# A change to a kernel

A Trainium2 kernel in raw Bass. Each change is traced through the code before it is run; then its result is given, and at the end why.

## The inputs

From the reference program:

~~~python
kernel_name = 'mk_vit_tower_d1_tok_img768_r4_26435b'
~~~

The reference program's inputs, by name, type and shape:

~~~text
x: float32 [16, 3, 96, 96]
L0_tok_W: float32 [768, 192]
L0_tok_b: float32 [192]
L0_tok_positions: float32 [1, 192, 14, 14]
L0_tok_cls_embedding: float32 [1, 1, 192]
L0_attn_w_qkv: float32 [576, 192]
L0_attn_w_proj: float32 [192, 192]
L0_attn_b_proj: float32 [192]
L0_ffn_router_w: float32 [16, 192]
L0_ffn_router_b: float32 [16]
L0_ffn_corr_bias: float32 [16]
L0_ffn_gWg: float32 [16, 192, 96]
L0_ffn_gbg: float32 [16, 96]
L0_ffn_gWu: float32 [16, 192, 96]
L0_ffn_gbu: float32 [16, 96]
L0_ffn_gWd: float32 [16, 96, 192]
L0_ffn_gbd: float32 [16, 192]
L0_ffn_sWg: float32 [192, 192]
L0_ffn_sbg: float32 [192]
L0_ffn_sWu: float32 [192, 192]
L0_ffn_sbu: float32 [192]
L0_ffn_sWd: float32 [192, 192]
L0_ffn_sbd: float32 [192]
~~~

## The kernel

This version passes the check below. Parts that the changes do not touch are left out, as marked.

~~~python
import numpy as np
import concourse.bass as bass
from concourse import mybir
from contextlib import ExitStack
IMAGES, CHANNELS, SIDE, PATCH = 16, 3, 96, 16
GRID = SIDE // PATCH
POS_SIDE = 14
D = 192
TOK = GRID * GRID + 1
T = IMAGES * TOK
TILES = [(t, min(128, T - t)) for t in range(0, T, 128)]
NT = len(TILES)
PATCH_K = CHANNELS * PATCH * PATCH // 128
HEAD, HALF_D = 16, D // 2
SLOT = 64
EVEN = TOK + 1
HALF_T = T // 2
HALF_I = IMAGES // 2
PAIRS = IMAGES // 2
EXPERTS, GROUPS, INNER = 16, 4, 96
PER_GROUP = EXPERTS // GROUPS
TOP_GROUPS, TOP_K, SCALE = 2, 4, 2.5
ROUTED, SHARED = EXPERTS * INNER, 2 * INNER
HID = ROUTED + SHARED
BLOCKS = [(a, min(128, SHARED - a)) for a in range(0, SHARED, 128)]
SHARED_MB = len(BLOCKS)
BLOCKS += [(a, 128) for a in range(SHARED, HID, 128)]
MB = len(BLOCKS)
PARTS = [(0, 2 * 128), (2 * 128, T - 2 * 128)]
PART_MAX = max(n for _, n in PARTS)
EARLY = 5
UNITS = [(m, j) for j in range(2) for m in range(EARLY)] + [(m, j) for m in range(EARLY, MB) for j in range(2)]
NU = len(UNITS)
LN_EPS, L1_EPS, SUM_EPS = 1e-5, 1e-12, 1e-20
XW = 3 * D + EXPERTS
XW_SPLITS = [(0, 2 * D), (2 * D, D + EXPERTS)]
CROWS = 2 * EXPERTS + 1
PAD, TAKEN = -3e38, 3e38
def rows_of(m):
    return BLOCKS[m][1]
_at = 0
COLS = {}
for _name, _n in (("token_is_patch", NT), ("b", D), ("base", NT * D), ("ident", 128), ("blocks", D), ("b_proj", D), ("w_proj", 2 * D), ("router_b", 1), ("corr", EXPERTS),
                  ("before", GROUPS * GROUPS), ("after", GROUPS * GROUPS), ("gate_b", MB), ("up_b", MB)):
    COLS[_name] = (_at, _at + _n)
    _at += _n
BASE_COLS = COLS["base"][0] + 2 * D
FIRST_COLS = COLS["blocks"][0]
SMALL_COLS = _at
CHUNK = 2
CHUNKS = MB // CHUNK
RAW_SLOTS = 3
ROUTE_AT, LAG = 12, 2
WEIGHED = [u for u in range(NU) if UNITS[u][0] < SHARED_MB] + [u for u in range(NU) if UNITS[u][0] >= SHARED_MB]
N_SHARED_UNITS = 2 * SHARED_MB
FIRST_OF, LAST_OF = ([WEIGHED.index(UNITS.index((m, j))) for m in range(MB)] for j in range(2))
BY_POOL = list(range(6, 13))
SCORES_AT, CHOOSE_AT = 7, 10
SPLIT_AHEAD = 4
FIRST_SPLITS = 6
SPLIT_AT = {0: 6, 2: 7}
SPLIT_AT.update({2 * m - SPLIT_AHEAD: m for m in range(8, MB)})
DOWN_SPLITS = 4
def by_vector(u):
    return u + 1 - sum(p <= u for p in BY_POOL)
def steps():
    at, step, w = [], 0, 0
    while w < NU:
        now = []
        while w < NU and len(now) < 2 and WEIGHED[w] <= step - LAG and (w < N_SHARED_UNITS or step >= ROUTE_AT):
            now.append(w)
            w += 1
        at.append(now)
        step += 1
    when = {w: s for s, now in enumerate(at) for w in now}
    down = {}
    for m in range(MB):
        for tiles, w in (((0, 1), FIRST_OF[m]), ((2, 3, 4), LAST_OF[m])) if m == MB - 1 else ((range(NT), LAST_OF[m]),):
            down.setdefault(max(when[w] + 2, ROUTE_AT + m), []).append((m, list(tiles)))
    return at, down
WEIGH_AT, DOWN_AT = steps()
STEPS = max(DOWN_AT) + 1
WEIGH_AT += [[]] * (STEPS - len(WEIGH_AT))
WARMING = 7
MOE_SLOTS = 8
T_SLOTS, S_SLOTS, H_SLOTS, BLOCK_SLOTS = 12, 2, 3, 3
def tower(nc, patches, patch_w_in, small, x_w, moe_w, down_w, down_b, spread, out):
    dt = mybir.dt
    f32, f32r = dt.float32, dt.float32r
    ALU = mybir.AluOpType
    ACT = mybir.ActivationFunctionType
    AX = mybir.AxisListType
    with ExitStack() as ctx:
        def sb(name, shape, t=f32):
            return ctx.enter_context(nc.sbuf_tensor(name, shape, t))
        def sem(name):
            return ctx.enter_context(nc.semaphore(name))
        patch_sb = sb("patch_sb", [128, PATCH_K * (T + D)])
        small_sb = sb("small_sb", [128, SMALL_COLS])
        xw_raw = sb("xw_raw", [128, 2, XW])
        moe_raw = sb("moe_raw", [128, RAW_SLOTS, CHUNK * 512])
        down_raw = patch_sb[:, 0:MB * D].rearrange("p (m d) -> p m d", d=D)
        down_b_raw = sb("down_b_raw", [CROWS, D])
        spread_raw = patch_sb[0:CROWS, MB * D:MB * D + ROUTED]
        xw_hi = sb("xw_hi", [128, 2, XW], f32r)
        xw_lo = sb("xw_lo", [128, 2, XW], f32r)
        moe_hi = sb("moe_hi", [128, MOE_SLOTS, 512], f32r)
        moe_lo = sb("moe_lo", [128, MOE_SLOTS, 512], f32r)
        down_hi = sb("down_hi", [128, MB, D], f32r)
        down_lo = sb("down_lo", [128, MB, D], f32r)
        down_b_hi = sb("down_b_hi", [CROWS, D], f32r)
        down_b_lo = sb("down_b_lo", [CROWS, D], f32r)
        spread_sb = sb("spread_sb", [CROWS, ROUTED], f32r)
        h_tok = sb("h_tok", [128, NT, D])
        h2_tok = sb("h2_tok", [128, NT, D])
        stats = sb("stats", [128, 2, 6])
        mean_var = sb("mean_var", [128, 2 * NT, 2])
        root = sb("root", [128, 2 * NT, 6])
        normed = sb("normed", [128, 3, D])
        split_tok = sb("split_tok", [128, 3, 2 * D], f32r)
        out_tok = sb("out_tok", [128, 2, D])
        x1T = sb("x1T", [128, 3, IMAGES, SLOT], f32r)
        x2T = x1T[:, :, :, :].rearrange("p i m t -> p i (m t)")[:, :, 0:T]
        sums = sb("sums", [HALF_D, 2, 2, 2, HALF_I])
        scale_qk = sb("scale_qk", [HALF_D, 2, 2, HALF_I])
        kv_tok = sb("kv_tok", [128, 4, 2 * D])
        wide = sb("wide", [128, max(IMAGES * D + 2 * T, T_SLOTS * PART_MAX)])
        kv_blocks = wide[0:HALF_D, 0:IMAGES * D].rearrange("p (i d) -> p i d", d=D)
        qT = wide[0:HALF_D, IMAGES * D:IMAGES * D + 2 * T].rearrange("p (m t) -> p m t", t=T)
        idle = wide[:, 0:64].bitcast(dt.bfloat16)
        prod = wide[:, 0:T_SLOTS * PART_MAX].rearrange("p (s t) -> p s t", t=PART_MAX)
        attn_hi = sb("attn_hi", [HALF_D, 2, T], f32r)
        attn_lo = sb("attn_lo", [HALF_D, 2, T], f32r)
        w_proj_hi = sb("w_proj_hi", [HALF_D, 2, D], f32r)
        w_proj_lo = sb("w_proj_lo", [HALF_D, 2, D], f32r)
        scoresT = sb("scoresT", [EXPERTS, T])
        scores = sb("scores", [128, NT, EXPERTS])
        choice = sb("choice", [128, NT, EXPERTS])
        pair_sums = sb("pair_sums", [128, NT * GROUPS, 6])
        group_s = sb("group_s", [128, NT, GROUPS])
        beaten = sb("beaten", [128, 2, NT, GROUPS * GROUPS])
        rank = sb("rank", [128, NT, GROUPS])
        masked = sb("masked", [128, NT, EXPERTS + TOP_K])
        top8 = sb("top8", [128, NT, 8])
        taken8 = sb("taken8", [128, NT, 8])
        marked = sb("marked", [128, NT, EXPERTS + TOP_K])
        weight = sb("weight", [128, NT, EXPERTS])
        w_sum = sb("w_sum", [128, 3, NT])
        combine = sb("combine", [128, NT, EXPERTS])
        combine_split = sb("combine_split", [128, NT, CROWS], f32r)
        combineT = sb("combineT", [CROWS, T], f32r)
        sig_g = sb("sig_g", [128, S_SLOTS, PART_MAX])
        up_b = sb("up_b", [128, 2, PART_MAX])
        hid = xw_raw[:, :, :].rearrange("p i n -> p (i n)")[:, 0:H_SLOTS * PART_MAX].rearrange("p (s t) -> p s t", t=PART_MAX)
        hid_hi = sb("hid_hi", [128, BLOCK_SLOTS, T], f32r)
        hid_lo = sb("hid_lo", [128, BLOCK_SLOTS, T], f32r)
        ps = ctx.enter_context(nc.psum_tensor("ps", [128, 8, 512], f32))
        def col(name):
            a, b = COLS[name]
            return small_sb[:, a:b]
        ident = col("ident")
        base = col("base").rearrange("p (t d) -> p t d", d=D)
        patch_w = patch_sb[:, PATCH_K * T:PATCH_K * (T + D)].rearrange("p (k d) -> p k d", d=D)
        w_proj = col("w_proj").rearrange("p (m d) -> p m d", d=D)
        split_f = split_tok[:, :, :].bitcast(f32)
        combine_split_f = combine_split[:, :, :].bitcast(f32)
        s_patch_0 = [sem(f"s_patch_0_{i}") for i in range(2)]
        s_patch = [sem(f"s_patch{t}") for t in range(NT)]
        s_patch_w = [sem(f"s_patch_w{i}") for i in range(2)]
        s_first, s_second, s_small = sem("s_first"), sem("s_second"), sem("s_small")
        s_xw, s_consts = sem("s_xw"), sem("s_consts")
        s_idle = sem("s_idle")
        s_moe_in = [sem(f"s_moe_in{i}") for i in range(RAW_SLOTS)]
        s_down_in = sem("s_down_in")
        s_moe_hi, s_moe_lo = sem("s_moe_hi"), sem("s_moe_lo")
        s_xw_hi, s_xw_lo = sem("s_xw_hi"), sem("s_xw_lo")
        s_down_hi, s_down_lo = sem("s_down_hi"), sem("s_down_lo")
        s_spread = sem("s_spread")
        s_zero = sem("s_zero")
        s_base = sem("s_base")
        s_embed = sem("s_embed")
        s_var = sem("s_var")
        s_root = sem("s_root")
        s_normed = sem("s_normed")
        s_tok_hi, s_tok_lo = sem("s_tok_hi"), sem("s_tok_lo")
        s_turned = sem("s_turned")
        s_xT = sem("s_xT")
        s_k, s_q = sem("s_k"), sem("s_q")
        s_qk_summed, s_q_copied, s_scale, s_qT = sem("s_qk_summed"), sem("s_q_copied"), sem("s_scale"), sem("s_qT")
        s_w_proj_hi, s_w_proj_lo = sem("s_w_proj_hi"), sem("s_w_proj_lo")
        s_kv, s_kv_tok = sem("s_kv"), sem("s_kv_tok")
        s_outer, s_blocks = sem("s_outer"), sem("s_blocks")
# ... lines 193 to 206 left out
        s_stored = [sem(f"s_stored{i}") for i in range(2)]
        s_dve, s_pool = sem("s_dve"), sem("s_pool")
        block = ctx.enter_context(nc.Block())
        @block.sync
        def _(sp):
            def load_small(a, b, sem_):
                sp.dma_start(small_sb[:, a:b], small[:, a:b]).then_inc(sem_, 16)
            def load_patches(t):
                a, n = TILES[t]
                sp.dma_start(patch_sb[:, PATCH_K * a:PATCH_K * (a + n)],
                             patches[:, PATCH_K * a:PATCH_K * (a + n)]).then_inc(s_patch[t], 16)
            def load_first_patches(i):
                n = PATCH_K // 2 * TILES[0][1]
                sp.dma_start(patch_sb[:, n * i:n * (i + 1)], patches[:, n * i:n * (i + 1)]).then_inc(s_patch_0[i], 16)
            half_w = PATCH_K * D // 2
            def load_patch_w(i):
                sp.dma_start(patch_sb[:, PATCH_K * T + half_w * i:PATCH_K * T + half_w * (i + 1)],
                             patch_w_in[:, half_w * i:half_w * (i + 1)]).then_inc(s_patch_w[i], 16)
            load_patch_w(0)
            load_first_patches(0)
            load_patch_w(1)
            load_first_patches(1)
            load_small(0, BASE_COLS, s_first)
            load_patches(1)
            load_patches(2)
            load_small(BASE_COLS, FIRST_COLS, s_second)
            load_patches(3)
            sp.dma_start(xw_raw[:, :, :], x_w).then_inc(s_xw, 16)
            load_patches(4)
            load_small(FIRST_COLS, SMALL_COLS, s_small)
            for c in range(CHUNKS):
                if c >= RAW_SLOTS:
                    sp.wait_ge(s_moe_hi, CHUNK * (c - RAW_SLOTS + 1))
                    sp.wait_ge(s_moe_lo, CHUNK * (c - RAW_SLOTS + 1))
                a = 512 * CHUNK * c
                sp.dma_start(moe_raw[:, c % RAW_SLOTS, :], moe_w[:, a:a + 512 * CHUNK]).then_inc(s_moe_in[c % RAW_SLOTS], 16)
                if c == RAW_SLOTS - 1:
                    sp.dma_start(down_b_raw[:, :], down_b).then_inc(s_consts, 16)
                    sp.wait_ge(s_embed, NT)
                    sp.dma_start(spread_raw, spread).then_inc(s_consts, 16)
                    sp.dma_start(down_raw, down_w).then_inc(s_down_in, 16)
            for t, (a, n) in enumerate(TILES):
                sp.wait_ge(s_out_tok, t + 1)
                sp.dma_start(out[a:a + n, :], out_tok[0:n, t % 2, :]).then_inc(s_stored[t % 2], 16)
            for i in range(2):
                sp.wait_ge(s_stored[i], 16 * len(range(i, NT, 2)))
# ... lines 253 to 255 left out
        def _(pe):
            def product(o, hi, lo, x, tokens_are_weights=False):
                terms = ((hi[0], 0), (lo[0], 0), (hi[0], 2), (hi[1], 1), (lo[1], 1))
                for i, (w, part) in enumerate(terms):
                    a, b = (x(part), w) if tokens_are_weights else (w, x(part))
                    last = pe.matmul(o, a, b, start=(i == 0), stop=(i == len(terms) - 1))
                return last
            def x_weights(a, b):
                return [xw_hi[:, i, a:b] for i in range(2)], [xw_lo[:, i, a:b] for i in range(2)]
            def embed(t):
                a, n = TILES[t]
                if t >= 1:
                    pe.wait_ge(s_patch[t], 16)
# ... lines 269 to 278 left out
            def turn(t):
                a, n = TILES[t % NT]
                if t == 0:
                    pe.wait_ge(s_second, 16)
# ... lines 283 to 292 left out
            def qk(j):
                pe.wait_ge(s_xT, 3 if j == 0 else NT)
                if j == 0:
                    pe.wait_ge(s_xw_hi, 1)
                    pe.wait_ge(s_xw_lo, 2)
                    pe.wait_ge(s_zero, 1)
                else:
                    pe.wait_ge(s_qk_summed, 4)
# ... lines 301 to 307 left out
            def kv(p):
                if p == 0:
                    pe.wait_ge(s_xw_hi, 2)
                    pe.wait_ge(s_xw_lo, 4)
                    pe.wait_ge(s_h, NT)
                if p == 4:
                    pe.wait_ge(s_xT, NT)
                if p >= 2:
                    pe.wait_ge(s_kv_tok, p - 1)
                product(ps[:, p % 2, 0:2 * D], *x_weights(D, 3 * D),
                        lambda i: x1T[:, i, 2 * p:2 * p + 2, :].rearrange("p m t -> p (m t)"), True).then_inc(s_kv, 1)
# ... lines 319 to 348 left out
            def project(t):
                a, n = TILES[t]
                half = 1 if a + n <= HALF_T else 2
                pe.wait_ge(s_attn_hi, 2 * half)
# ... lines 353 to 365 left out
            def router(j):
                a, n = PARTS[j]
                pe.wait_ge(s_xT, NT + 2 if j == 0 else 2 * NT)
                pe.wait_ge(s_attn_lo, 4)
                product(ps[0:EXPERTS, 7 if j == 0 else 4, 0:n], *x_weights(3 * D, XW),
                        lambda i: x2T[:, i, a:a + n]).then_inc(s_logits, 1)
            def turn_scores():
                pe.wait_ge(s_scoresT, 2)
                for t, (a, n) in enumerate(TILES):
                    last = pe.transpose(ps[0:n, 5, EXPERTS * t:EXPERTS * (t + 1)], scoresT[:, a:a + n],
                                        ident[0:EXPERTS, 0:EXPERTS])
                last.then_inc(s_scores_ps, 1)
            def hidden(u, at, bank, done):
                m, j = UNITS[u]
                a, n = PARTS[j]
                r = rows_of(m)
                at *= r
                hi, lo = moe_hi[:, m % MOE_SLOTS, :], moe_lo[:, m % MOE_SLOTS, :]
                product(ps[0:r, bank + u % 2, 0:n],
                        [hi[:, at:at + r], hi[:, at + r:at + 2 * r]], [lo[:, at:at + r], lo[:, at + r:at + 2 * r]],
                        lambda i: x2T[:, i, a:a + n]).then_inc(done, 1)
# ... lines 387 to 399 left out
            def up(u):
                if u >= 2:
                    if u - 2 in BY_POOL:
                        pe.wait_ge(s_up_copied, BY_POOL.index(u - 2) + 1)
                    else:
                        pe.wait_ge(s_prod, by_vector(u - 2))
                hidden(u, 2, 2, s_up)
            def spread_combine(w):
                m, j = UNITS[WEIGHED[w]]
                if m < SHARED_MB:
                    return
                a, n = PARTS[j]
                pe.wait_ge(s_hid, w)
                c = BLOCKS[m][0] - SHARED
                pe.matmul(ps[:, 7, 0:n], spread_sb[:, c:c + 128], combineT[:, a:a + n],
                          start=True, stop=True).then_inc(s_spread_ps, 1)
            def turn_combine():
                pe.wait_ge(s_combine, 1)
                for t, (a, n) in enumerate(TILES):
                    bank, c = (7, 128 * t) if t < 4 else (6, 0)
                    last = pe.transpose(ps[0:CROWS, bank, c:c + n], combine_split_f[0:n, t, :], ident[0:n, 0:n])
                last.then_inc(s_combine_ps, 1)
            def gather(t):
                return ps[0:TILES[t][1], 4 + t // 2, D * (t % 2):D * (t % 2 + 1)]
            def down_bias():
                pe.wait_ge(s_combineT, 2)
                pe.wait_ge(s_down_hi, 1 + DOWN_SPLITS)
                pe.wait_ge(s_down_lo, 1 + DOWN_SPLITS)
                for t, (a, n) in enumerate(TILES):
                    for i, w in enumerate((down_b_hi, down_b_lo)):
                        pe.matmul(gather(t), combineT[:, a:a + n], w[:, :], start=(i == 0 and t % 2 == 0), stop=False,
                                  skip_group_check=True)
            def down(m, tiles):
                r = rows_of(m)
                upto = LAST_OF[m] if TILES[tiles[-1]][0] >= PARTS[1][0] else FIRST_OF[m]
                pe.wait_ge(s_hid_hi, upto + 1)
                pe.wait_ge(s_hid_lo, upto + 1)
                for t in tiles:
                    a, n = TILES[t]
                    for i, (x, w) in enumerate(((hid_hi, down_hi), (hid_hi, down_lo), (hid_lo, down_hi))):
                        last = pe.matmul(gather(t), x[0:r, m % BLOCK_SLOTS, a:a + n], w[0:r, m, :], start=False,
                                         stop=(m == MB - 1 and i == 2), skip_group_check=True)
                    if m == MB - 1:
                        last.then_inc(s_down, 1)
                if m < MB - 1:
                    last.then_inc(s_block_down, 1)
            pe.wait_ge(s_idle, 1)
            for _ in range(WARMING):
                pe.matmul(ps[:, 7, :], idle, idle.unsqueeze(1).broadcast_to([128, 4, 128]), start=True, stop=True)
            embed(0)
            embed(1)
            embed(2)
            embed(3)
            turn(0)
            embed(4)
            turn(1)
            turn(2)
            qk(0)
            kv(0)
            turn(3)
            kv(1)
            turn(4)
            kv(2)
            outer(0)
            qk(1)
            outer(1)
            kv(3)
            outer(2)
            outer(3)
            kv(4)
            attend(0, 0)
            kv(5)
            outer(4)
            attend(0, 1)
            kv(6)
            kv(7)
            outer(5)
            project(0)
            outer(6)
            project(1)
            outer(7)
            attend(1, 0)
            attend(1, 1)
            turn(5)
            project(2)
            turn(6)
            project(3)
            project(4)
            for step in range(STEPS):
                if step == 2:
                    router(0)
                    turn(7)
                if step == 3:
                    turn(8)
                if step == 4:
                    turn(9)
                if step == 5:
                    router(1)
                if step == 6:
                    turn_scores()
                if step == ROUTE_AT:
                    turn_combine()
                    down_bias()
                    pe.wait_ge(s_spread, 1)
                weigh_now = WEIGH_AT[step]
                for w in weigh_now[:1]:
                    spread_combine(w)
                if step < NU:
                    gate(step)
                for w in weigh_now[1:]:
                    spread_combine(w)
                if step < NU:
                    up(step)
                for m, tiles in DOWN_AT.get(step, []):
                    down(m, tiles)
        @block.scalar
        def _(act):
            def root_of(t):
                n = TILES[t % NT][1]
                act.wait_ge(s_var, t + 1)
                act.activation(root[0:n, t, 1:2], root[0:n, t, 0:1], ACT.Sqrt).then_inc(s_root, 1)
            def high_of(t):
                n = TILES[t % NT][1]
                act.wait_ge(s_normed, t + 1)
                if t >= 3:
                    act.wait_ge(s_turned, t - 2)
                act.activation(split_tok[0:n, t % 3, 0:D], normed[0:n, t % 3, :], ACT.Copy).then_inc(s_tok_hi, 1)
            def take_xT(t):
                a, n = TILES[t % NT]
                act.wait_ge(s_turned, t + 1)
                turned = ps[:, turn_bank[t], 0:384].rearrange("p (i t) -> p i t", i=3)
                if t >= NT:
                    last = act.activation(x2T[:, :, a:a + n], turned[:, :, 0:n], ACT.Copy)
                else:
                    first, end = -(-a // TOK), (a + n) // TOK
                    k = first * TOK - a
                    w = (end - first) * TOK
                    if k:
                        act.activation(x1T[:, :, first - 1, TOK - k:TOK], turned[:, :, 0:k], ACT.Copy)
                    for i in range(3):
                        last = act.activation(x1T[:, i, first:end, 0:TOK],
                                              turned[:, i, k:k + w].rearrange("p (m t) -> p m t", t=TOK), ACT.Copy)
                    if k + w < n:
                        last = act.activation(x1T[:, :, end, 0:n - k - w], turned[:, :, k + w:n], ACT.Copy)
                last.then_inc(s_xT, 1)
            def split_moe(m):
                c = m // CHUNK
                w = 4 * rows_of(m)
                act.wait_ge(s_moe_in[c % RAW_SLOTS], 16 * (c // RAW_SLOTS + 1))
                if m >= MOE_SLOTS:
                    act.wait_ge(s_up, 1 + max(u for u in range(NU) if UNITS[u][0] == m - MOE_SLOTS))
                act.activation(moe_hi[:, m % MOE_SLOTS, 0:w], moe_raw[:, c % RAW_SLOTS, 512 * (m % CHUNK):512 * (m % CHUNK) + w],
                               ACT.Copy).then_inc(s_moe_hi, 1)
            def copy_q(j):
                for m in range(2):
                    act.wait_ge(s_q, 2 * j + m + 1)
                    act.wait_ge(s_qk_summed, 4 * j + m + 3)
                    act.activation(qT[:, m, HALF_T * j:HALF_T * (j + 1)].rearrange("p (i t) -> p i t", t=TOK),
                                   ps[0:HALF_D, 6 + m, 0:HALF_I * EVEN].rearrange("p (i t) -> p i t", t=EVEN)[:, :, 0:TOK],
                                   ACT.Copy).then_inc(s_q_copied, 1)
            def copy_kv(p):
                act.wait_ge(s_kv, p + 1)
                if p >= 4:
                    act.wait_ge(s_outer, p - 3)
                act.activation(kv_tok[:, p % 4, :], ps[:, p % 2, 0:2 * D], ACT.Copy).then_inc(s_kv_tok, 1)
            def high_attn(j, m):
                act.wait_ge(s_attn, 2 * j + m + 1)
                act.activation(attn_hi[:, m, HALF_T * j:HALF_T * (j + 1)], ps[0:HALF_D, 6 + m, 0:HALF_T],
                               ACT.Copy).then_inc(s_attn_hi, 1)
            def split_down(i):
                a, n = MB * i // DOWN_SPLITS, MB * (i + 1) // DOWN_SPLITS
                act.activation(down_hi[:, a:n, :], down_raw[:, a:n, :], ACT.Copy).then_inc(s_down_hi, 1)
            for t in range(NT):
                root_of(t)
                if t >= 1:
                    high_of(t - 1)
                if t == 2:
                    act.wait_ge(s_xw, 16)
                    for c, n in XW_SPLITS:
                        act.activation(xw_hi[:, :, c:c + n], xw_raw[:, :, c:c + n], ACT.Copy).then_inc(s_xw_hi, 1)
                if t >= 2:
                    take_xT(t - 2)
            high_of(4)
            copy_q(0)
            copy_kv(0)
            take_xT(3)
            copy_kv(1)
            take_xT(4)
            copy_kv(2)
            copy_q(1)
            act.wait_ge(s_small, 16)
            act.activation(w_proj_hi[:, :, :], w_proj[0:HALF_D, :, :], ACT.Copy).then_inc(s_w_proj_hi, 1)
            split_moe(0)
            copy_kv(3)
            split_moe(1)
            copy_kv(4)
            split_moe(2)
            split_moe(3)
            high_attn(0, 0)
            copy_kv(5)
            split_moe(4)
            high_attn(0, 1)
            copy_kv(6)
            split_moe(5)
            copy_kv(7)
            act.wait_ge(s_consts, 32)
            act.activation(down_b_hi[:, :], down_b_raw[:, :], ACT.Copy).then_inc(s_down_hi, 1)
            act.wait_ge(s_down_in, 16)
            split_down(0)
            split_down(1)
            root_of(5)
            act.activation(spread_sb[:, :], spread_raw, ACT.Copy).then_inc(s_spread, 1)
            root_of(6)
            high_of(5)
            high_attn(1, 0)
            high_attn(1, 1)
            high_of(6)
            take_xT(5)
            take_xT(6)
            root_of(7)
            split_down(2)
            root_of(8)
            high_of(7)
            split_down(3)
            root_of(9)
            high_of(8)
            def sigmoid(u):
                m, j = UNITS[u]
                n, r = PARTS[j][1], rows_of(m)
                act.wait_ge(s_gate, u + 1)
                if u >= S_SLOTS:
                    act.wait_ge(s_gated, u - S_SLOTS + 1)
                act.activation(sig_g[0:r, u % S_SLOTS, 0:n], ps[0:r, u % 2, 0:n], ACT.Sigmoid,
                               bias=col("gate_b")[0:r, m:m + 1]).then_inc(s_sig, 1)
            def scores_of(j):
                a, n = PARTS[j]
                act.wait_ge(s_logits, j + 1)
                act.activation(scoresT[:, a:a + n], ps[0:EXPERTS, 7 if j == 0 else 4, 0:n], ACT.Sigmoid,
                               bias=col("router_b")[0:EXPERTS, :]).then_inc(s_scoresT, 1)
            def high_hid(w):
                m, j = UNITS[WEIGHED[w]]
                (a, n), r = PARTS[j], rows_of(m)
                act.wait_ge(s_hid, w + 1)
                if m >= BLOCK_SLOTS:
                    act.wait_ge(s_block_down, m - BLOCK_SLOTS + 1)
                act.activation(hid_hi[0:r, m % BLOCK_SLOTS, a:a + n], hid[0:r, w % H_SLOTS, 0:n],
                               ACT.Copy).then_inc(s_hid_hi, 1)
            def copy_up(u):
                m, j = UNITS[u]
                n, r, i = PARTS[j][1], rows_of(m), BY_POOL.index(u)
                act.wait_ge(s_up, u + 1)
                if i >= 2:
                    act.wait_ge(s_prod_pool, i - 1)
                act.activation(up_b[0:r, i % 2, 0:n], ps[0:r, 2 + u % 2, 0:n], ACT.Identity,
                               bias=col("up_b")[0:r, m:m + 1]).then_inc(s_up_copied, 1)
            for step in range(STEPS):
                if step < NU:
                    sigmoid(step)
                    if step in BY_POOL:
                        copy_up(step)
                if step == 0:
                    high_of(9)
                if step == 1:
                    scores_of(0)
                    take_xT(7)
                if step == 2:
                    take_xT(8)
                if step == 3:
                    take_xT(9)
                if step == 4:
                    scores_of(1)
                if step >= 1:
                    for w in WEIGH_AT[step - 1]:
                        high_hid(w)
                if step in SPLIT_AT:
                    split_moe(SPLIT_AT[step])
            for w in WEIGH_AT[STEPS - 1]:
                high_hid(w)
        @block.gpsimd
        def _(pool):
            def low(o, x, hi, done):
                pool.tensor_tensor(o, x, hi.bitcast(f32), ALU.subtract).then_inc(done, 1)
            def split_moe(m):
                c = m // CHUNK
                w = 4 * rows_of(m)
                pool.wait_ge(s_moe_hi, m + 1)
                low(moe_lo[:, m % MOE_SLOTS, 0:w], moe_raw[:, c % RAW_SLOTS, 512 * (m % CHUNK):512 * (m % CHUNK) + w],
                    moe_hi[:, m % MOE_SLOTS, 0:w], s_moe_lo)
            def low_tok(t):
                n = TILES[t % NT][1]
                pool.wait_ge(s_tok_hi, t + 1)
                pool.tensor_tensor(split_tok[0:n, t % 3, D:D + 64], normed[0:n, t % 3, 128:D],
                                   split_f[0:n, t % 3, 128:D], ALU.subtract)
                pool.tensor_tensor(split_tok[0:n, t % 3, D + 64:2 * D], normed[0:n, t % 3, 0:128],
                                   split_f[0:n, t % 3, 0:128], ALU.subtract).then_inc(s_tok_lo, 1)
            def low_down(i):
                a, n = MB * i // DOWN_SPLITS, MB * (i + 1) // DOWN_SPLITS
                pool.wait_ge(s_down_hi, i + 2)
                low(down_lo[:, a:n, :], down_raw[:, a:n, :], down_hi[:, a:n, :], s_down_lo)
            def scale_q(j):
                for m in range(2):
                    q = qT[:, m, HALF_T * j:HALF_T * (j + 1)].rearrange("p (i t) -> p i t", t=TOK)
                    pool.wait_ge(s_q_copied, 2 * j + m + 1)
                    pool.wait_ge(s_scale, j + 1)
                    pool.tensor_tensor(q, q, scale_qk[:, j, m, :].unsqueeze(2).broadcast_to([HALF_D, HALF_I, TOK]),
                                       ALU.mult).then_inc(s_qT, 1)
            links = [0]
            def link(ins):
                links[0] += 1
                ins.then_inc(s_pool, 1)
                pool.wait_ge(s_pool, links[0])
            pool.memset(x1T[:, :, :, TOK:SLOT].bitcast(f32), 0.0)
            pool.memset(scores[:, :, :], 0.0)
            pool.memset(masked[:, :, :], PAD)
            pool.memset(taken8[:, :, :], PAD)
            pool.memset(combine_split[:, :, 2 * EXPERTS:CROWS].bitcast(f32), 1.0).then_inc(s_zero, 1)
            low_tok(0)
            low_tok(1)
            for t in range(2, NT + 1):
                c, n = XW_SPLITS[(t - 2) // 2]
                pool.wait_ge(s_xw_hi, (t - 2) // 2 + 1)
                i = t % 2
                low(xw_lo[:, i, c:c + n], xw_raw[:, i, c:c + n], xw_hi[:, i, c:c + n], s_xw_lo)
                if t < NT:
                    low_tok(t)
            scale_q(0)
            pool.wait_ge(s_small, 16)
            for t, (a, n) in enumerate(TILES):
                pool.wait_ge(s_h, t + 1)
                pool.tensor_tensor(h2_tok[0:n, t, :], h_tok[0:n, t, :], col("b_proj")[0:n, :], ALU.add).then_inc(s_hb, 1)
            scale_q(1)
            pool.wait_ge(s_w_proj_hi, 1)
            low(w_proj_lo[:, :, :], w_proj[0:HALF_D, :, :], w_proj_hi[:, :, :], s_w_proj_lo)
            for m in range(FIRST_SPLITS):
                split_moe(m)
            pool.wait_ge(s_down_hi, 1)
            low(down_b_lo[:, :], down_b_raw[:, :], down_b_hi[:, :], s_down_lo)
            low_down(0)
            low_tok(5)
            low_tok(6)
            low_down(1)
            low_tok(7)
            low_tok(8)
            low_tok(9)
            low_down(2)
            low_down(3)
            def mask_groups():
                pool.wait_ge(s_beaten, 2)
                for i, order in enumerate(("before", "after")):
                    ins = pool.tensor_tensor(beaten[:, i, :, :], beaten[:, i, :, :],
                                             col(order).unsqueeze(1).broadcast_to([128, NT, GROUPS * GROUPS]), ALU.mult)
                link(ins)
                link(pool.tensor_tensor(beaten[:, 0, :, :], beaten[:, 0, :, :], beaten[:, 1, :, :], ALU.add))
                by = beaten[:, 0, :, :].rearrange("p t (g o) -> p (t g) o", o=GROUPS)
                link(pool.tensor_tensor(by[:, :, 0:2], by[:, :, 0:2], by[:, :, 2:4], ALU.add))
                link(pool.tensor_tensor(rank[:, :, :].rearrange("p t g -> p (t g)").unsqueeze(2),
                                        by[:, :, 0:1], by[:, :, 1:2], ALU.add))
                link(pool.tensor_scalar(rank[:, :, :], rank[:, :, :], TOP_GROUPS - 0.5, None, ALU.is_lt))
                g = rank[:, :, :].unsqueeze(3).broadcast_to([128, NT, GROUPS, PER_GROUP])
                link(pool.tensor_tensor(choice[:, :, :].rearrange("p t (g e) -> p t g e", e=PER_GROUP),
                                        choice[:, :, :].rearrange("p t (g e) -> p t g e", e=PER_GROUP), g, ALU.mult))
                pool.tensor_scalar(masked[:, :, 0:EXPERTS], choice[:, :, :], 0.0, None, ALU.add).then_inc(s_masked, 1)
            for step in range(STEPS):
                if step == SCORES_AT:
                    mask_groups()
                if step in BY_POOL:
                    i = BY_POOL.index(step)
                    m, j = UNITS[step]
                    n, r = PARTS[j][1], rows_of(m)
                    p = prod[0:r, step % T_SLOTS, 0:n]
                    pool.wait_ge(s_gated, step + 1)
                    pool.wait_ge(s_up_copied, i + 1)
                    pool.tensor_tensor(p, p, up_b[0:r, i % 2, 0:n], ALU.mult).then_inc(s_prod_pool, 1)
                for w in WEIGH_AT[step]:
                    m, j = UNITS[WEIGHED[w]]
                    (a, n), r = PARTS[j], rows_of(m)
                    pool.wait_ge(s_hid_hi, w + 1)
                    low(hid_lo[0:r, m % BLOCK_SLOTS, a:a + n], hid[0:r, w % H_SLOTS, 0:n],
                        hid_hi[0:r, m % BLOCK_SLOTS, a:a + n], s_hid_lo)
                if step in SPLIT_AT:
                    split_moe(SPLIT_AT[step])
        @block.vector
        def _(dve):
            links = [0]
            def mark(ins):
                links[0] += 1
                ins.then_inc(s_dve, 1)
                return links[0]
            def link(ins):
                dve.wait_ge(s_dve, mark(ins))
            def layer_norm(tiles, first, h, between=None):
                for i in range(len(tiles) + 1):
                    new = first + tiles[i] if i < len(tiles) else None
                    old = first + tiles[i - 1] if 1 <= i <= len(tiles) else None
                    if new is not None:
                        t, n = new, TILES[new % NT][1]
                        row, s_row = h(t % NT)
                    if old is not None:
                        o, k = old, TILES[old % NT][1]
                        v, r, g, y = (root[0:k, o, c:c + 1] for c in (0, 1, 2, 3))
                        dve.wait_ge(s_root, o + 1)
                        g_at = mark(dve.reciprocal(g, r))
                    if new is not None:
                        dve.wait_ge(*s_row)
                        a = mark(dve.bn_stats(stats[0:n, t % 2, :], row))
                    if old is not None:
                        dve.wait_ge(s_dve, g_at)
                        y_at = mark(dve.scalar_tensor_tensor(out=y, in0=g, scalar=v, in1=g, op0=ALU.mult, op1=ALU.mult))
                    if new is not None:
                        dve.wait_ge(s_dve, a)
                        a = mark(dve.bn_aggr(mean_var[0:n, t, :], stats[0:n, t % 2, :]))
                    if old is not None:
                        dve.wait_ge(s_dve, y_at)
                        c_at = mark(dve.tensor_scalar(root[0:k, o, 4:5], y, -0.5, 1.5, ALU.mult, ALU.add))
                    if new is not None:
                        dve.wait_ge(s_dve, a)
                        dve.tensor_scalar(root[0:n, t, 0:1], mean_var[0:n, t, 1:2], LN_EPS, None, ALU.add).then_inc(s_var, 1)
                    if old is not None:
                        dve.wait_ge(s_dve, c_at)
                        y_at = mark(dve.tensor_tensor(root[0:k, o, 5:6], root[0:k, o, 4:5], g, ALU.mult))
                    if old is not None:
                        if o >= 3:
                            dve.wait_ge(s_tok_lo, o - 2)
                        dve.wait_ge(s_dve, y_at)
                        hrow = (h_tok if first == 0 else h2_tok)[0:k, o % NT, :]
                        dve.tensor_scalar(normed[0:k, o % 3, :], hrow, mean_var[0:k, o, 0:1], root[0:k, o, 5:6],
                                          ALU.subtract, ALU.mult).then_inc(s_normed, 1)
                    if between:
                        between(i)
            def base_of(t):
                n = TILES[t][1]
                dve.wait_ge(s_first if t < 2 else s_second, 16)
                dve.scalar_tensor_tensor(out=base[0:n, t, :], in0=col("b")[0:n, :],
                                         scalar=col("token_is_patch")[0:n, t:t + 1], in1=base[0:n, t, :],
                                         op0=ALU.mult, op1=ALU.add).then_inc(s_base, 1)
            def base_between(i):
                if i + 2 < NT:
                    base_of(i + 2)
            def embedded(t):
                n = TILES[t][1]
                dve.wait_ge(s_embed, t + 1)
                dve.wait_ge(s_base, t + 1)
                dve.tensor_tensor(h_tok[0:n, t, :], ps[0:n, t % 2, 0:D], base[0:n, t, :], ALU.add).then_inc(s_h, 1)
                return h_tok[0:n, t, :], (s_h, t + 1)
            def attended(t):
                n = TILES[t][1]
                dve.wait_ge(s_proj, t + 1)
                dve.wait_ge(s_hb, t + 1)
                dve.tensor_tensor(h2_tok[0:n, t, :], ps[0:n, proj_bank[t], 0:D], h2_tok[0:n, t, :],
                                  ALU.add).then_inc(s_h2, 1)
                return h2_tok[0:n, t, :], (s_h2, t + 1)
            def qk_sums(j):
                for kind, ready, bank in ((0, s_k, 4), (1, s_q, 6)):
                    for m in range(2):
                        dve.wait_ge(ready, 2 * j + m + 1)
                        dve.tensor_reduce(sums[:, j, kind, m, :],
                                          ps[0:HALF_D, bank + m, 0:HALF_I * EVEN]
                                          .rearrange("p (i t) -> p i t", t=EVEN)[:, :, 0:TOK],
                                          AX.X, ALU.add, apply_absolute_value=True).then_inc(s_qk_summed, 1)
            def qk_scale(j):
                dve.wait_ge(s_qk_summed, 4 * (j + 1))
                link(dve.tensor_scalar(sums[:, j, :, :, :], sums[:, j, :, :, :], L1_EPS, None, ALU.max))
                link(dve.reciprocal(sums[:, j, :, :, :], sums[:, j, :, :, :]))
                dve.tensor_tensor(scale_qk[:, j, :, :], sums[:, j, 0, :, :], sums[:, j, 1, :, :],
                                  ALU.mult).then_inc(s_scale, 1)
            def mask(p):
                dve.wait_ge(s_outer, p + 1)
                b = 2 + 2 * (p % 2)
                dve.tensor_tensor(kv_blocks[:, 2 * p:2 * p + 2, :], ps[0:HALF_D, b:b + 2, 0:D],
                                  col("blocks")[0:HALF_D, :].unsqueeze(1).broadcast_to([HALF_D, 2, D]),
                                  ALU.mult).then_inc(s_blocks, 1)
            def low_attn(j, m):
                tok = slice(HALF_T * j, HALF_T * (j + 1))
                dve.wait_ge(s_attn_hi, 2 * j + m + 1)
                dve.tensor_tensor(attn_lo[:, m, tok], ps[0:HALF_D, 6 + m, 0:HALF_T],
                                  attn_hi[:, m, tok].bitcast(f32), ALU.subtract).then_inc(s_attn_lo, 1)
            dve.memset(idle, 0.0).then_inc(s_idle, 1)
            base_of(0)
            base_of(1)
            layer_norm(range(NT), 0, embedded, base_between)
            qk_sums(0)
            qk_scale(0)
            dve.wait_ge(s_small, 16)
# ... lines 883 to 892 left out
            def low_between(i):
                if i == 0:
                    mask(6)
                    mask(7)
                if i == 1:
                    low_attn(1, 0)
# ... lines 899 to 901 left out
            def gated(u):
                m, j = UNITS[u]
                n, r = PARTS[j][1], rows_of(m)
                dve.wait_ge(s_gate, u + 1)
                dve.wait_ge(s_sig, u + 1)
                dve.scalar_tensor_tensor(out=prod[0:r, u % T_SLOTS, 0:n], in0=ps[0:r, u % 2, 0:n],
                                         scalar=col("gate_b")[0:r, m:m + 1], in1=sig_g[0:r, u % S_SLOTS, 0:n],
                                         op0=ALU.add, op1=ALU.mult).then_inc(s_gated, 1)
            def times_up(u):
                m, j = UNITS[u]
                n, r = PARTS[j][1], rows_of(m)
                dve.wait_ge(s_up, u + 1)
                dve.wait_ge(s_gated, u + 1)
                dve.scalar_tensor_tensor(out=prod[0:r, u % T_SLOTS, 0:n], in0=ps[0:r, 2 + u % 2, 0:n],
                                         scalar=col("up_b")[0:r, m:m + 1], in1=prod[0:r, u % T_SLOTS, 0:n],
                                         op0=ALU.add, op1=ALU.mult).then_inc(s_prod, 1)
# ... lines 918 to 933 left out
            def take_scores():
                dve.wait_ge(s_zero, 1)
                dve.wait_ge(s_scores_ps, 1)
                full = NT - 1
                n = TILES[full][1]
                dve.tensor_copy(scores[:, 0:full, :],
                                ps[:, 5, 0:EXPERTS * full].rearrange("p (t e) -> p t e", e=EXPERTS)).then_inc(s_scores, 1)
                dve.tensor_copy(scores[0:n, full, :], ps[0:n, 5, EXPERTS * full:EXPERTS * NT]).then_inc(s_scores, 1)
                dve.wait_ge(s_scores, 2)
                link(dve.tensor_tensor(choice[:, :, :], scores[:, :, :],
                                       col("corr").unsqueeze(1).broadcast_to([128, NT, EXPERTS]), ALU.add))
            def group_scores():
                c = choice[:, :, :].rearrange("p t (g e) -> p (t g) e", e=PER_GROUP)
                dve.tensor_tensor(pair_sums[:, :, 0:2], c[:, :, 0:2], c[:, :, 2:4], ALU.add)
                dve.tensor_tensor(pair_sums[:, :, 2:4], c[:, :, 0:4:2], c[:, :, 1:4:2], ALU.add)
                dve.tensor_tensor(pair_sums[:, :, 4:5], c[:, :, 0:1], c[:, :, 3:4], ALU.add)
                link(dve.tensor_tensor(pair_sums[:, :, 5:6], c[:, :, 1:2], c[:, :, 2:3], ALU.add))
                link(dve.tensor_reduce(group_s[:, :, :], pair_sums[:, :, :], AX.X, ALU.max))
            def compare_groups():
                for i, op in enumerate((ALU.is_ge, ALU.is_gt)):
                    out4 = beaten[:, i, :, :].rearrange("p t (g o) -> p t g o", o=GROUPS)
                    dve.tensor_tensor(out4, group_s[:, :, :].unsqueeze(2).broadcast_to([128, NT, GROUPS, GROUPS]),
                                      group_s[:, :, :].unsqueeze(3).broadcast_to([128, NT, GROUPS, GROUPS]),
                                      op).then_inc(s_beaten, 1)
            def expert_choice():
                dve.wait_ge(s_masked, 1)
                for t in range(NT):
                    ins = dve.max(top8[:, t, :], masked[:, t, 0:EXPERTS])
                link(ins)
                link(dve.tensor_copy(taken8[:, :, 0:TOP_K], top8[:, :, 0:TOP_K]))
                for t in range(NT):
                    ins = dve.match_replace(marked[:, t, :], taken8[:, t, :], masked[:, t, :], TAKEN)
                link(ins)
            def combine_weights():
                link(dve.scalar_tensor_tensor(out=weight[:, :, :], in0=marked[:, :, 0:EXPERTS], scalar=TAKEN,
                                              in1=scores[:, :, :], op0=ALU.is_equal, op1=ALU.mult))
                link(dve.tensor_reduce(w_sum[:, 0, :], weight[:, :, :], AX.X, ALU.add))
                link(dve.tensor_scalar(w_sum[:, 1, :], w_sum[:, 0, :], SUM_EPS, None, ALU.add))
                link(dve.reciprocal(w_sum[:, 2, :], w_sum[:, 1, :]))
                link(dve.scalar_tensor_tensor(out=combine[:, :, :], in0=weight[:, :, :], scalar=SCALE,
                                              in1=w_sum[:, 2, :].unsqueeze(2).broadcast_to([128, NT, EXPERTS]),
                                              op0=ALU.mult, op1=ALU.mult))
                link(dve.tensor_copy(combine_split[:, :, 0:EXPERTS], combine[:, :, :]))
                dve.tensor_tensor(combine_split[:, :, EXPERTS:2 * EXPERTS], combine[:, :, :],
                                  combine_split_f[:, :, 0:EXPERTS], ALU.subtract).then_inc(s_combine, 1)
            def take_combine():
                dve.wait_ge(s_combine_ps, 1)
                dve.tensor_copy(combineT[:, 0:512], ps[0:CROWS, 7, 0:512]).then_inc(s_combineT, 1)
                dve.tensor_copy(combineT[:, 512:T], ps[0:CROWS, 6, 0:T - 512]).then_inc(s_combineT, 1)
            for step in range(STEPS):
# ... lines 984 to 1000 left out
                if step < NU and step not in BY_POOL:
                    times_up(step)
            for t, (a, n) in enumerate(TILES):
                dve.wait_ge(s_down, min(NT, t // 2 * 2 + 2))
                if t >= 2:
# ... lines 1006 to 1008 left out
def kernel(**inputs):
# ... lines 1010 to 1013 left out
    def rows128(a):
        k = -(-a.shape[0] // 128)
        full = np.zeros((k * 128, a.shape[1]), f)
        full[:a.shape[0]] = a
        return full.reshape(k, 128, -1).transpose(1, 0, 2)
    def blocks128(shared, routed):
        return np.concatenate([rows128(shared), rows128(routed)], axis=1)
# ... lines 1021 to 1023 left out
    cols = rows128(cols.reshape(-1, T))
    patches = np.concatenate([cols[:, :, a:a + n].reshape(128, -1) for a, n in TILES], axis=1)
    near = np.arange(GRID) * POS_SIDE // GRID
    pos = g["tok_positions"][0][:, near][:, :, near].reshape(D, -1).T
    base = np.concatenate([g["tok_cls_embedding"].reshape(1, D), pos])
    small = np.zeros((128, SMALL_COLS), f)
    def put(name, a, rows=128):
        lo, hi = COLS[name]
        small[:rows, lo:hi] = a
# ... lines 1033 to 1035 left out
    put("base", rows128(np.tile(base, (IMAGES, 1))).reshape(128, -1))
    patch_w = rows128(g["tok_W"]).reshape(128, -1)
    heads = np.arange(HALF_D) // HEAD
    put("blocks", np.tile((heads[:, None] == heads).astype(f), (1, 2)), HALF_D)
# ... lines 1040 to 1048 left out
    def x_side(w):
        return np.stack([w[:128], np.concatenate([w[128:], w[128:]])], axis=1)
# ... lines 1051 to 1063 left out
    for name, a in (("patches", patches), ("patch_w", patch_w), ("small", small), ("x_w", x_w), ("moe_w", moe_w), ("down_w", down_w),
# ... lines 1065 to 1067 left out
        args.append(nc.dram_tensor(f"in_{name}", a.shape, mybir.dt.from_np(a.dtype), kind="ExternalInput").ap())
    args.append(nc.dram_tensor("out_tokens", (T, D), mybir.dt.float32, kind="ExternalOutput").ap())
# ... lines 1070 to 1073 left out
~~~

## The check

Each version is built for the chip and then run in the instruction-level simulator with its race detector on. The run must end, and the outputs must be finite and agree with the reference within bounds. A version can fail by a data race, a semaphore race, a deadlock, NaN or inf, wrong values, a read of memory that it has not written, or a refusal by the build. The simulator fills memory that was never written with NaN and refuses most reads of bytes that still belong to an earlier tile.

## Change 1, to the kernel above

~~~diff
--- before.py
+++ after.py
@@ -113,6 +113,7 @@
         spread_sb = sb("spread_sb", [CROWS, ROUTED], f32r)
         h_tok = sb("h_tok", [128, NT, D])
         h2_tok = sb("h2_tok", [128, NT, D])
+        half_power = sb("half_power", [128, 1])
         stats = sb("stats", [128, 2, 6])
         mean_var = sb("mean_var", [128, 2 * NT, 2])
         root = sb("root", [128, 2 * NT, 6])
@@ -514,10 +515,6 @@
                     down(m, tiles)
         @block.scalar
         def _(act):
-            def root_of(t):
-                n = TILES[t % NT][1]
-                act.wait_ge(s_var, t + 1)
-                act.activation(root[0:n, t, 1:2], root[0:n, t, 0:1], ACT.Sqrt).then_inc(s_root, 1)
             def high_of(t):
                 n = TILES[t % NT][1]
                 act.wait_ge(s_normed, t + 1)
@@ -570,7 +567,6 @@
                 a, n = MB * i // DOWN_SPLITS, MB * (i + 1) // DOWN_SPLITS
                 act.activation(down_hi[:, a:n, :], down_raw[:, a:n, :], ACT.Copy).then_inc(s_down_hi, 1)
             for t in range(NT):
-                root_of(t)
                 if t >= 1:
                     high_of(t - 1)
                 if t == 2:
@@ -607,21 +603,16 @@
             act.wait_ge(s_down_in, 16)
             split_down(0)
             split_down(1)
-            root_of(5)
             act.activation(spread_sb[:, :], spread_raw, ACT.Copy).then_inc(s_spread, 1)
-            root_of(6)
             high_of(5)
             high_attn(1, 0)
             high_attn(1, 1)
             high_of(6)
             take_xT(5)
             take_xT(6)
-            root_of(7)
             split_down(2)
-            root_of(8)
             high_of(7)
             split_down(3)
-            root_of(9)
             high_of(8)
             def sigmoid(u):
                 m, j = UNITS[u]
@@ -685,6 +676,10 @@
                 pool.wait_ge(s_moe_hi, m + 1)
                 low(moe_lo[:, m % MOE_SLOTS, 0:w], moe_raw[:, c % RAW_SLOTS, 512 * (m % CHUNK):512 * (m % CHUNK) + w],
                     moe_hi[:, m % MOE_SLOTS, 0:w], s_moe_lo)
+            def root_of(t):
+                n = TILES[t % NT][1]
+                pool.wait_ge(s_var, t + 1)
+                pool.tensor_tensor(root[0:n, t, 1:2], root[0:n, t, 0:1], half_power[0:n, :], ALU.pow).then_inc(s_root, 1)
             def low_tok(t):
                 n = TILES[t % NT][1]
                 pool.wait_ge(s_tok_hi, t + 1)
@@ -713,12 +708,18 @@
             pool.memset(masked[:, :, :], PAD)
             pool.memset(taken8[:, :, :], PAD)
             pool.memset(combine_split[:, :, 2 * EXPERTS:CROWS].bitcast(f32), 1.0).then_inc(s_zero, 1)
+            pool.memset(half_power[:, :], -0.5)
+            root_of(0)
+            root_of(1)
             low_tok(0)
+            root_of(2)
             low_tok(1)
             for t in range(2, NT + 1):
                 c, n = XW_SPLITS[(t - 2) // 2]
                 pool.wait_ge(s_xw_hi, (t - 2) // 2 + 1)
                 i = t % 2
+                if t + 1 < NT:
+                    root_of(t + 1)
                 low(xw_lo[:, i, c:c + n], xw_raw[:, i, c:c + n], xw_hi[:, i, c:c + n], s_xw_lo)
                 if t < NT:
                     low_tok(t)
@@ -735,10 +736,15 @@
             pool.wait_ge(s_down_hi, 1)
             low(down_b_lo[:, :], down_b_raw[:, :], down_b_hi[:, :], s_down_lo)
             low_down(0)
+            root_of(5)
+            root_of(6)
             low_tok(5)
             low_tok(6)
             low_down(1)
+            root_of(7)
+            root_of(8)
             low_tok(7)
+            root_of(9)
             low_tok(8)
             low_tok(9)
             low_down(2)
~~~

### Trace

1. The diff, hunk by hunk.
   - A new SBUF tensor `half_power` [128, 1] f32, 4 bytes per partition.
   - ScalarE's `root_of` definition goes, with its calls for t = 0..9.
   - GpSimd gains `root_of(t)`: wait `s_var` ≥ t+1, `tensor_tensor` with `ALU.pow` into `root[.., t, 1:2]`, increment `s_root`.
   - GpSimd gains `memset(half_power, -0.5)` after the memset that increments `s_zero`, then `root_of` calls 0..4 around `low_tok` and `low(xw_lo…)`.
   - GpSimd gains calls 5..9 around `low_down` and `low_tok`.

2. Operand legality. `root` and `half_power` are both SBUF; GpSimd never touches PSUM here. Shapes are [n, 1] on all three operands, n = 128 or 80 (T = 592, five tiles). Starts are partition 0, fp32. The Trainium skill does not say whether GpSimd takes pow; nothing printed forbids it.

3. Counts on `s_root`. The producer was ScalarE, one per t in order; now GpSimd, one per t in order: 0, 1, 2, then t=2 gives `root_of(3)`, t=3 gives `root_of(4)`, t=4 and t=5 give none, then 5, 6, 7, 8, 9. Ten increments. `dve.wait_ge(s_root, o + 1)` is met in order by one engine only.

4. Could the new GpSimd order deadlock in the first norm? `root_of(1)` needs `s_var` = 2, which VectorE issues at i=1 before `normed` of tile 0, after `s_root` = 1. So `low_tok(0)` behind it still gets `s_tok_hi` = 1. `root_of(4)` needs `s_var` = 5, issued at i=4 before the `s_tok_lo` ≥ 1 wait for o=3; it needs `s_root` = 4, already given. `s_xw_hi` comes from ScalarE after `high_of(1)`, needing `s_normed` = 2 and so `s_root` = 2, already given. This half drains, as far as the printed lines show.

5. And in the second norm? `low_down(0)` needs `s_down_hi` = 2, from `split_down(0)`, now ahead of every second-norm wait on ScalarE. `root_of(6)` needs tile 1 projected; `project(1)` stands before `turn(5)`. `root_of(7)` needs `project(2)`, behind `turn(5)`, fed by `low_tok(5)`, already issued. `root_of(8)` needs `project(3)`, behind `turn(6)`, fed by `low_tok(6)`. `root_of(9)` needs `s_var` = 10, before `normed` of 8. No cycle appears; the bodies of `project` and `turn` are partly left out.

6. Who writes `half_power` before its first read? `pool.memset(half_power[:, :], -0.5)` has no increment, and `root_of(0)` waits only on `s_var`, which VectorE gives. No semaphore orders memset and read. The Trainium skill's GPSIMD page says consecutive Pool instructions are no barrier between different Q7 cores, but core k starts the next instruction after finishing its own share. Partition p is written and read by the same core here, so that cross-core hazard does not arise. Against this, `mask_groups` uses `link` on similar same-partition chains, so a detector may still demand a wait. This remains a possible race.

7. What value lands in `root[.., 1:2]`? Before: `ACT.Sqrt` of v, so r = sqrt(v). Now: v to the power -0.5, so r = 1/sqrt(v).

8. Does the consumer follow? VectorE is untouched: `dve.reciprocal(g, r)` gives g = sqrt(v), where it was 1/sqrt(v). Then `y = g*v*g` = v², where it was about 1. `root[.., 4:5]` = 1.5 - 0.5·v², and `root[.., 5:6]` = that times sqrt(v).

9. Numbers: v = 0.25 should give scale 2; it now gives 0.5 × (1.5 - 0.03125) = 0.734. v = 4 should give 0.5; it gives 2 × (1.5 - 8) = -13. Only v near 1 agrees. The refinement does not repair this, since it assumes g is already near 1/sqrt(v).

10. Could it be hidden downstream? The scale multiplies `normed`, which feeds all of q, k, v, the router and the experts. The L1 scaling covers q and k only; v, the gate/up products and router sigmoid keep the error, for ten tile passes. Values stay finite for v > 0, and LN_EPS keeps v positive, so NaN is not implied.

11. Weighing: the wrong exponent sign against the remaining reciprocal is certain on every schedule; the memset-to-pow ordering on GpSimd is a possible race that depends on how same-engine accesses are judged. Build and deadlock look clean. The forecast is finite values away from the reference, with a race report as the main alternative.

Verdict before the run: it gives wrong values (chance of passing: 3 in 100).

### Result

The version failed with a data race.

~~~text
RaceCondition: Single-core race (core 0)
READ(half_power) without proper synchronization with prior op WRITE(half_power) which is Pool instruction #10, but this READ is only synchronized with Pool instructions through #4.
Prior Instruction I-1515 :  PL Memset out=[dt.float32@half_power_set:[[1, 128], [1, 1]]] mode=Const constant=3204448256 
Current Instruction I-1517 :  PL TensorTensor wait:S[s_var]>=1 out=[dt.float32@root_set+1:[[60, 128], [1, 1]]] in=[dt.float32@root_set:[[60, 128], [1, 1]], dt.float32@half_power_set:[[1, 128], [1, 1]]] op=AluOpType.pow  update:S[s_root]++1
~~~

## Trying a fix

Step 6 found this race: I-1515, Pool #10, is the `half_power` memset; I-1517 is `root_of(0)`, waiting only `s_var` >= 1 and covered through Pool #4. Linking the memset covers every `root_of`. Constant 3204448256 is -0.5, the fault of steps 7 to 9, mended in the same line.

~~~diff
--- before.py
+++ after.py
@@ -709,5 +709,5 @@
             pool.memset(taken8[:, :, :], PAD)
             pool.memset(combine_split[:, :, 2 * EXPERTS:CROWS].bitcast(f32), 1.0).then_inc(s_zero, 1)
-            pool.memset(half_power[:, :], -0.5)
+            link(pool.memset(half_power[:, :], 0.5))
             root_of(0)
             root_of(1)
~~~

`link` raises `s_pool` at the memset's completion and Pool waits for it before any `pow`; `links[0]` carries the count on into `mask_groups`, so its later waits stay matched. With 0.5 the unchanged `reciprocal` again receives sqrt(v). The wait depends on Pool alone and adds no deadlock. The remaining risks are the accuracy of `pow` and an ordering or wait cycle in left-out lines; both look small. Chance of passing: 84 in 100.

The patched version passed the check.

The run confirms that the linked memset, together with the exponent 0.5, passes the check; neither half of the line was tested alone, and the patched version was not run on a chip. The pow stays on GpSimd. Given up are the exponent -0.5 and any overlap of `root_of(0)` with the memset's completion. The second fault could also be mended on VectorE, by taking column 1 as `g` without `dve.reciprocal`.

## Why change 1 failed

The rule comes from the message: a Pool read of bytes that an earlier Pool instruction wrote needs a wait, direct or through another engine, on a semaphore increment that covers that write, or an explicit drain between the two; queue order alone is not accepted. Before the change the square root's call on ScalarE was given no constant tensor, and `s_var` ordered the one tensor that it named as input. The second rule is arithmetic: a consumer that takes the reciprocal must be handed the root itself, so the exponent has to be positive.

On a chip, memset and read both start at partition 0, so each Q7 core reads partitions it wrote itself. The GPSIMD page warns only of partitions that a different core wrote and has each core finish its share before the next instruction; whether a core's own write has landed before its next read it does not state. Harm is unclear.

The trace in hindsight. Step 6 found the pair and named `link`, and its account of the cores holds, but it left the pair at "This remains a possible race". For a Pool read of bytes that an earlier Pool instruction wrote, which core serves a partition does not decide what the race detector demands. The printed `link`, which puts `s_pool` and a wait between dependent Pool instructions on the same partitions in `mask_groups`, showed what the passing code does for such a pair, and `root_of(0)` had nothing like it. Step 11 then ranked the race as only "possible" and below the wrong values. The unordered pair is in every schedule, and it is met before any output is compared.

Steps 7 to 9 are arithmetically right, but the failing run stopped before wrong values could show. The patched version changes the exponent in the same line as the race, so no run shows that second fault by itself.

To carry over. When a GpSimd instruction reads what an earlier GpSimd instruction wrote, a constant set by a memset included, look before the read for a semaphore wait that covers the write, directly or through another engine, or for an explicit drain; queue order and a shared core map do not satisfy the race detector.
